# A change to a kernel

A Trainium2 kernel in raw Bass. Each change is traced through the code before it is run; then its result is given, and at the end why.

## The inputs

From the reference program:

~~~python
kernel_name = 'mk_metaformer_d1_conv_nchw1024_r4_504821'
~~~

The reference program's inputs, by name, type and shape:

~~~text
x: float32 [8, 256, 16, 16]
L0_conv_w1: float32 [8, 8]
L0_conv_b1: float32 [8]
L0_conv_gn_gamma: float32 [8]
L0_conv_gn_beta: float32 [8]
L0_conv_w_dw: float32 [8, 1, 3, 3]
L0_conv_b_dw: float32 [8]
L0_conv_w_pw: float32 [8, 8]
L0_conv_b_pw: float32 [8]
L0_conv_w_fp: float32 [8, 8]
L0_conv_b_fp: float32 [8]
L0_ffn_Wg: float32 [256, 8]
L0_ffn_W1: float32 [8, 256, 1024]
L0_ffn_b1: float32 [8, 1024]
L0_ffn_W2: float32 [8, 1024, 256]
L0_ffn_b2: float32 [8, 256]
~~~

## The kernel

This version passes the check below. Parts that the changes do not touch are left out, as marked.

~~~python
from contextlib import ExitStack
import numpy as np
import concourse.bass as bass
from concourse import mybir
ALU = mybir.AluOpType
ACT = mybir.ActivationFunctionType
AX_X = mybir.AxisListType.X
F32 = mybir.dt.float32
F16 = mybir.dt.float16
I32 = mybir.dt.int32
U32 = mybir.dt.uint32
P = 128
B, C, H, W = 8, 256, 16, 16
PX = H * W
NTOK = B * PX
NBLK = NTOK // P
CG = 8
HALVES = C // P
NT = B * HALVES
PAD = H + 2
KW = W // 2 + 1
NF = H * KW
NMIX = 2 * NF + H + W
TAPS = 3
E, F, TOP_K = 8, 1024, 2
DC, FC = C // P, F // P
SLOTS_MOST = NTOK * TOP_K
TILES = SLOTS_MOST // P + E - 1
# ... lines 29 to 35 stand in the diff
NSTG = 2
UNROLL = 4
# ... lines 38 to 41 left out
def _columns(widths):
    at, out = 0, {}
    for name, n in widths:
# ... lines 45 to 54 stand in the diff
def build(nc, x_tok, x_chan, const, const16, params, w1, w2, b2, out):
    with ExitStack() as ctx:
        def sb(name, shape, dt=F32):
            return ctx.enter_context(nc.sbuf_tensor(name, shape, dt))
        def sem(name):
            return ctx.enter_context(nc.semaphore(name))
        xn_rows = nc.dram_tensor("xn_rows", [TROWS, 2 * C], F16, kind="Internal").ap()
# ... lines 62 to 65 left out
        x_cm = late[:, 0:NT * PX].rearrange("p (t n) -> p t n", n=PX)
# ... lines 67 to 71 left out
        b2f = late[:, o:o + E * C]
        b2hi = late[:, o + E * C:o + E * C * 3 // 2].bitcast(F16)
        o += NT * PX
        mag = late[:, o:o + NT * NF].rearrange("p (t n) -> p t n", n=NF)
# ... lines 76 to 79 left out
        xt = sb("xt", [P, NBLK, C])
        fb = sb("fb", [P, 6144])
        cst = sb("cst", [P, NCONST])
        c16 = sb("c16", [P, NC16], F16)
        par = sb("par", [P, NPAR])
        b2c = sb("b2c", [P, E * C], F16)
        def view(at, n, dt=F32):
            v = fb[:, at:at + n]
# ... lines 88 to 103 stand in the diff
        hhi = view(3584, F, F16).rearrange("p (s n) -> p s n", s=2)
        hlo = view(4608, F, F16).rearrange("p (s n) -> p s n", s=2)
# ... lines 106 to 110 left out
        eps_c, eps_g = eps[:, 0:1], eps[:, 1:2]
# ... lines 112 to 115 left out
        prow = sb("prow", [P, 16 * CG])
        pcol = sb("pcol", [P, 32])
        wgc = sb("wgc", [P, HALVES, E])
# ... lines 119 to 127 left out
        s2r = sb("s2r", [NT, 4, P])
# ... lines 129 to 132 left out
        bias = sb("bias", [P, NT])
        fm = sb("fm", [P, NT, H])
        tmv = sb("tmv", [P, NBLK, 2])
# ... lines 136 to 143 stand in the diff
        slot = sb("slot", [P, NBLK, E])
# ... lines 145 to 157 stand in the diff
        def h_ps(s):
            return ps[:, 1 + 2 * s:3 + 2 * s, :].rearrange("p b n -> p (b n)")
        def y_ps(s):
            return ps[:, 5 + s, :]
        const_in = sem("const_in")
        x_in = [sem(f"x_in{i}") for i in range(4)]
        stg_in = [sem(f"stg_in{i}") for i in range(NSTG)]
        raw_in = [sem(f"raw_in{i}") for i in range(2 * (E - EARLY))]
        b2_in = sem("b2_in")
        b2_step = sem("b2_step")
        xcm_in = sem("xcm_in")
        spare_set = sem("spare_set")
        t_out = sem("t_out")
        xn_out = [sem(f"xn_out{i}") for i in range(2)]
# ... lines 172 to 175 left out
        dve_step = sem("dve_step")
        pad_zero = sem("pad_zero")
# ... lines 178 to 183 left out
        var_t = sem("var_t")
        dev_t = sem("dev_t")
        tr_done = sem("tr_done")
        tr_copied = sem("tr_copied")
        dft_done = sem("dft_done")
        sq_done = sem("sq_done")
        mag_done = sem("mag_done")
        root_done = sem("root_done")
        fm_done = sem("fm_done")
        rf_done = sem("rf_done")
        gate_mm = sem("gate_mm")
        gate_sig = sem("gate_sig")
# ... lines 196 to 199 left out
        exp_in = sem("exp_in")
        exp_done = sem("exp_done")
# ... lines 202 to 205 left out
        map_done = sem("map_done")
# ... lines 207 to 209 left out
        t_done = sem("t_done")
        xn_done = sem("xn_done")
        xhi_done = sem("xhi_done")
        xlo_done = sem("xlo_done")
        logit_mm = sem("logit_mm")
        logit_done = sem("logit_done")
        sigl_done = sem("sigl_done")
        sel_done = sem("sel_done")
        prefix_mm = sem("prefix_mm")
        hot_done = sem("hot_done")
        table_mm = sem("table_mm")
        table_done = sem("table_done")
        b2_done = sem("b2_done")
        b2_zero = sem("b2_zero")
# ... lines 224 to 237 left out
        def wpiece(n, part):
            at = (n // 2) * EXPERT
            if n % 2 == 0:
                return wt[:, at + part * PIECE:at + (part + 1) * PIECE]
            return wt[:, at + 2 * PIECE:at + EXPERT].rearrange("p (f v d) -> p f v d", f=FC, v=2)[:, :, part, :]
# ... lines 243 to 248 stand in the diff
        w2_dram = w2.rearrange("e (c p) d -> e p c d", p=P)
        out_rows = out[0:NTOK, :].rearrange("(k p) c -> p k c", p=P)
        xn_dram = xn_rows[0:NTOK, :].rearrange("(k p) c -> p k c", p=P)
        x_dram = x_tok.rearrange("(k p) c -> p k c", p=P)
        col = lambda name, k=0: par[:, PAR[name].start + k:PAR[name].start + k + 1]
        cc = lambda name: cst[:, CONST[name]]
# ... lines 255 to 265 left out
        def _(sp):
# ... lines 267 to 274 left out
            sp.wait_ge(b2_zero, 2)
            sp.dma_start(xn_rows[NTOK:TROWS, :], zrow).then_inc(spare_set, 16)
            sp.dma_start(out[NTOK:TROWS, :], zrow.bitcast(F32)).then_inc(spare_set, 16)
            def load(n, arrived):
                src = (w1_dram if n % 2 == 0 else w2_dram)[n // 2]
                dst = raw(n).rearrange("p (c f) -> p c f", c=DC if n % 2 == 0 else FC)
                sp.dma_start(dst, src).then_inc(arrived, 16)
# ... lines 282 to 326 stand in the diff
                if n == 0:
                    pool.wait_ge(b2_done, 1)
                pool.wait_ge(scaled_done, n // 2 + 1)
# ... lines 330 to 336 stand in the diff
                    pool.wait_ge(tr_copied, B)
                g.tensor_tensor(
                    out=gated[:, t].rearrange("p (h w) -> p h w", w=W), in0=xln_pad[:, t, 1:1 + H, 1:1 + W],
                    in1=sg[:, t, 0:H].unsqueeze(2).broadcast_to([P, H, W]), op=ALU.mult).then_inc(gate_row, 1)
            for u in range(NT // 2):
                if u == 0:
                    pool.wait_ge(fm_done, 1)
                if u >= 2:
                    pool.wait_ge(map_done, u - 1)
                for s in range(2):
                    t = 2 * u + s
                    g.tensor_tensor(
# ... lines 349 to 356 stand in the diff
            pool.wait_ge(spare_set, 32)
            pool.wait_ge(t_out, 16 * B)
            for s in range(2):
                pool.wait_ge(xn_out[s], 16 * (B // 2))
# ... lines 361 to 397 left out
        def _(act):
            pieces = [0]
            def split_hi():
                n = pieces[0]
                pieces[0] += 1
                if n < 2 * EARLY:
                    act.wait_ge(stg_in[n % NSTG], 16 * (n // NSTG + 1))
                else:
                    act.wait_ge(raw_in[n - 2 * EARLY], 16)
                k = n - 2 * EARLY
                if k >= NSTG:
                    act.wait_ge(lo_odd if k % 2 else lo_done, n // 2)
                elif k >= 0:
                    act.wait_ge(logit_mm, 1)
                    act.wait_ge(zt_done, B)
                nc.scalar.activation(wpiece(n, 0), staged(n), ACT.Copy, scale=WS).then_inc(hi_done, 1)
# ... lines 414 to 427 stand in the diff
                    act.wait_ge(var_c, b + 3)
                    deviation(rstd[:, 2 * b + 4:2 * b + 6], mv[:, 2 * b + 4:2 * b + 6, 1], eps_c, dev_c)
                act.wait_ge(tr_done, b + 1)
                nc.scalar.activation(inner(2 * b, 2), ps[:, b % 2, :].rearrange("p (t h w) -> p t h w", t=2, w=W),
                                     ACT.Copy).then_inc(tr_copied, 1)
                for t in (2 * b, 2 * b + 1):
                    act.wait_ge(dft_done, t + 1)
                    if t >= 2:
# ... lines 436 to 452 stand in the diff
            act.wait_ge(gate_mm, 1)
            for g in range(2):
                n = NT // 2
# ... lines 456 to 470 stand in the diff
                    if t == 0:
                        act.wait_ge(coef_done, 5)
                    if t >= 2:
                        act.wait_ge(z_done, t - 1)
                    nc.scalar.activation(sig[:, t % 2, :], ps[:, WB[u % 2], (t % 2) * PX:(t % 2 + 1) * PX],
                                         ACT.Sigmoid, bias=bias[:, t:t + 1]).then_inc(sig_done, 1)
            def rows_hi(b):
                for k in (2 * b, 2 * b + 1):
                    act.wait_ge(xn_done, k + 1)
# ... lines 480 to 501 stand in the diff
                i, s = UNROLL * j + n, n % 2
                e = act.value_load(texp[0:1, bass.ds(i, 1)], min_val=0, max_val=E - 1)
# ... lines 504 to 514 left out
        def _(pe):
# ... lines 516 to 546 left out
            def taps(u):
                if u >= 2:
                    pe.wait_ge(shift_done, u - 1)
                for k in range(TAPS):
                    m = pe.matmul(ps[0:96, QB[u % 2], :], tapw[:, k, :],
                                  xln_pad[:, 2 * u:2 * u + 2, 1:1 + H, k:k + W],
                                  start=(k == 0), stop=(k == TAPS - 1))
                m.then_inc(taps_mm, 1)
            def rest(u):
# ... lines 556 to 562 stand in the diff
                for t in (2 * u, 2 * u + 1):
                    pe.wait_ge(coef_done, t + 1 if t < 4 else t + 2)
                    m = pe.matmul(ps[:, WB[u % 2], (t % 2) * PX:(t % 2 + 1) * PX], coefw[:, t % 4, :], gated[:, t, :],
# ... lines 566 to 585 stand in the diff
                for k in range(2):
                    for a in range(HALVES):
                        m = pe.transpose(ps[:, 2 + b % 2, (2 * k + a) * P:(2 * k + a + 1) * P],
                                         z[:, 2 * b + a, k * P:(k + 1) * P], ident)
# ... lines 590 to 604 stand in the diff
                back(b)
            pe.wait_ge(sel_done, 1)
# ... lines 607 to 610 left out
            for k in range(NBLK):
                n = NBLK - k
                m = pe.matmul(pre[:, k + 1:NBLK + 1, :], ones16,
# ... lines 614 to 625 stand in the diff
            pe.wait_ge(hi_done, 2 * E)
# ... lines 627 to 672 left out
                    pe.matmul(y_ps(s)[:, 0:C], c16[:, C16["bias"]], b2c[:, bass.ds(e2 * C, C)],
                              start=False, stop=True).then_inc(l2_mm, 1)
# ... lines 675 to 680 left out
        def _(dve):
            v = nc.vector
            steps = [0]
            def link(ins):
                steps[0] += 1
                ins.then_inc(dve_step, 1)
                dve.wait_ge(dve_step, steps[0])
            def split_lo(n):
                dve.wait_ge(hi_done, n + 1)
                v.scalar_tensor_tensor(out=wpiece(n, 1), in0=staged(n), scalar=WS, in1=wpiece(n, 0),
                                       op0=ALU.mult, op1=ALU.subtract).then_inc(lo_odd, 1)
            def diag(dst, row):
# ... lines 693 to 706 stand in the diff
                for k in (2 * b, 2 * b + 1):
                    ins = v.bn_stats(bn6[:, k, :], xt[:, k, :])
                link(ins)
                for k in (2 * b, 2 * b + 1):
                    ins = v.bn_aggr(mv[:, k, :], bn6[:, k, :])
                ins.then_inc(var_c, 1)
            def norm_c(b):
                dve.wait_ge(dev_c, b + 1)
                link(v.reciprocal(rstd[:, 2 * b:2 * b + 2], rstd[:, 2 * b:2 * b + 2]))
                for k in (2 * b, 2 * b + 1):
                    ins = v.tensor_scalar(xln_tok[:, k, :], xt[:, k, :], mv[:, k, 0:1], rstd[:, k:k + 1],
                                          ALU.subtract, ALU.mult)
                ins.then_inc(ln_done, 1)
            def power(t):
                dve.wait_ge(sq_done, t + 1)
                if t == 0:
# ... lines 723 to 732 stand in the diff
            link(v.tensor_scalar(s1row, e1, pcol[:, 2:3], None, ALU.mult))
            v.tensor_tensor(out=prow[:, 3 * CG:4 * CG], in0=s1row, in1=par[:, PAR["wpw"]], op=ALU.mult)
            link(v.tensor_tensor(out=prow[:, 4 * CG:5 * CG], in0=s1row, in1=cc("own"), op=ALU.mult))
# ... lines 736 to 764 left out
                power(2 * (b - 2) + 1)
# ... lines 766 to 772 stand in the diff
            v.tensor_tensor(out=r3[:, :, 0:1], in0=tot[:, :].unsqueeze(2), in1=rc[:, :, H - 1:H], op=ALU.subtract)
            v.tensor_tensor(out=r3[:, :, 2:3], in0=tot[:, :].unsqueeze(2), in1=rc[:, :, 0:1], op=ALU.subtract)
            for n, c in ((0, W - 1), (1, 0)):
                v.tensor_copy(q3[:, :, 1, n:n + 1], rc[:, :, H + c:H + c + 1])
                for d, r in ((0, H - 1), (2, 0)):
                    ins = v.tensor_tensor(out=q3[:, :, d, n:n + 1], in0=rc[:, :, H + c:H + c + 1],
# ... lines 779 to 788 left out
            def gate(t):
                dve.wait_ge(gate_row, t + 1)
                gv = gated[:, t].rearrange("p (h w) -> p h w", w=W)
                v.tensor_tensor(out=gv, in0=gv, in1=sg[:, t, H:H + W].unsqueeze(1).broadcast_to([P, H, W]),
                                op=ALU.mult).then_inc(gated_done, 1)
            dve.wait_ge(small_mm, 2)
            logits = ps[0:NT, 5, 128:256].rearrange("p (g c) -> p g c", c=CG)
            row = lambda n: s2r[:, n, :].rearrange("p (g c) -> p g c", c=CG)
# ... lines 797 to 806 stand in the diff
                    dve.wait_ge(gated_done, t)
                    v.bn_stats(gbn6[:, t - 1, :], gated[:, t - 1, :])
            dve.wait_ge(gated_done, NT)
            link(v.bn_stats(gbn6[:, NT - 1, :], gated[:, NT - 1, :]))
# ... lines 811 to 816 stand in the diff
            link(v.reciprocal(s2s[:, 0, :], s2s[:, 1, :]))
            v.tensor_tensor(out=row(2), in0=row(1), in1=wide(0), op=ALU.mult).then_inc(small_ready, 1)
# ... lines 819 to 826 left out
            v.tensor_scalar(bterm[:, :], bterm[:, :], pcol[:, 15:16], None, ALU.add).then_inc(small_ready, 1)
            def weigh(t):
                if t >= 4:
                    dve.wait_ge(map_done, t // 2 - 1)
                v.tensor_scalar(coefw[:, t % 4, :], cc("blocks"), coef[:, t:t + 1], None, ALU.mult).then_inc(coef_done, 1)
            dve.wait_ge(dve_step, steps[0])
            for t in range(4):
# ... lines 834 to 839 stand in the diff
                                in1=sig[:, t % 2, :].rearrange("p (h w) -> p h w", w=W), op=ALU.mult).then_inc(z_done, 1)
            def add_x(b):
                dve.wait_ge(zt_done, b + 1)
                v.tensor_tensor(out=xt[:, 2 * b:2 * b + 2, :], in0=ps[:, 2 + b % 2, :].rearrange("p (k c) -> p k c", c=C),
                                in1=xt[:, 2 * b:2 * b + 2, :], op=ALU.add).then_inc(t_done, 1)
            def stats_t(b):
                dve.wait_ge(t_done, b + 1)
                for k in (2 * b, 2 * b + 1):
                    ins = v.bn_stats(bn6[:, k, :], xt[:, k, :])
                link(ins)
# ... lines 850 to 901 stand in the diff
            link(v.tensor_tensor(out=over, in0=cnt[:, :].unsqueeze(2).broadcast_to([P, E, NBLK]),
# ... lines 903 to 905 left out
            link(v.tensor_tensor(out=low, in0=cc("before").rearrange("p (e j) -> p e j", j=E),
                                 in1=tcnt[:, 0, :].unsqueeze(1).broadcast_to([P, E, E]), op=ALU.mult))
# ... lines 908 to 914 left out
            for a in range(TOP_K):
                v.tensor_tensor(out=picked[:, a, 0], in0=pick[:, a], in1=slot[:, :, :], op=ALU.mult)
                ins = v.tensor_tensor(out=picked[:, a, 1], in0=pick[:, a], in1=sgl[:, :, :], op=ALU.mult)
            link(ins)
            link(v.tensor_reduce(out=psum_pick[:, :, :, :].rearrange("p a v k -> p (a v k)"),
                                 in_=picked.rearrange("p a v k e -> p (a v k) e"), axis=AX_X, op=ALU.add))
# ... lines 921 to 951 stand in the diff
                if n >= 2:
# ... lines 953 to 986 left out
def _constants():
# ... lines 988 to 993 left out
    resize = np.zeros((CG, H))
    np.add.at(resize, (lo, np.arange(H)), 1 - (pos - lo))
# ... lines 996 to 1006 stand in the diff
    n = np.arange(NF)
# ... lines 1008 to 1011 left out
    dft = np.concatenate([cos[quarter], cos[(quarter - 4) % 16]], 1) / np.sqrt(PX)
    dft = np.concatenate([dft, px[:, None] // W == np.arange(H), px[:, None] % W == np.arange(W)], 1)
    c[:, CONST["dft"]] = dft.reshape(DC, P, NMIX).transpose(1, 0, 2).reshape(P, -1)
    h = np.zeros((P, NC16), np.float16)
    h[:, C16["ident"]] = np.eye(P)
# ... lines 1017 to 1022 stand in the diff
    from concourse.bass_utils import run_bass_kernel_spmd
# ... lines 1024 to 1027 left out
    par = np.zeros((P, NPAR), np.float32)
# ... lines 1029 to 1054 left out
~~~

## The check

Each version is built for the chip and then run in the instruction-level simulator with its race detector on. The run must end, and the outputs must be finite and agree with the reference within bounds. A version can fail by a data race, a semaphore race, a deadlock, NaN or inf, wrong values, a read of memory that it has not written, or a refusal by the build. The simulator fills memory that was never written with NaN and refuses most reads of bytes that still belong to an earlier tile.

## Change 1, to the kernel above

~~~diff
--- before.py
+++ after.py
@@ -29,7 +29,8 @@
 TCOL = TILES + 1
 TROWS = NTOK + P
 EPS_C, EPS_G = 1e-6, 1e-5
-XS, WS, HS = 64.0, 256.0, 16.0
+XS, WS, HS, GS = 64.0, 256.0, 16.0, 16384.0
+LOW = -3e38
 PIECE = DC * F
 EXPERT = 4 * PIECE
 EARLY = 4
@@ -45,10 +46,10 @@
         out[name] = slice(at, at + n)
         at += n
     return out, at
-CONST, NCONST = _columns([("ident", P), ("blocks", P), ("resize", H), ("own", CG), ("iota", P),
-                          ("tiles", TCOL), ("before", E * E), ("steps", NBLK), ("token", NBLK),
-                          ("spare", 1), ("spread", P), ("dft", DC * NMIX)])
-C16, NC16 = _columns([("ident", P), ("earlier", P), ("ones", P), ("bias", P)])
+CONST, NCONST = _columns([("ident", P), ("blocks", P), ("resize", H), ("own", CG),
+                          ("tiles", TCOL), ("before", E * E), ("steps", NBLK), ("token", NBLK), ("rev", E),
+                          ("spare", 1), ("minusrow", 1), ("spread", P), ("dft", DC * NMIX)])
+C16, NC16 = _columns([("ident", P), ("earlier", P), ("ones", P), ("bias", P), ("iota", P), ("tiles", TCOL)])
 PAR, NPAR = _columns([("w1", CG), ("wpw", CG), ("wdw", 9), ("b1", 1), ("gamma", 1), ("beta", 1),
                       ("bdw", 1), ("bpw", 1), ("bfp", 1), ("betarow", CG), ("wfp", CG * CG),
                       ("bpwrow", P), ("wg", HALVES * E), ("b1e", E * FC)])
@@ -88,16 +89,16 @@
             return v if dt is F32 else v.bitcast(dt)
         tapw = view(1024, TAPS * 96).rearrange("p (k m) -> p k m", m=96)
         coefw = view(1312, 4 * P).rearrange("p (t m) -> p t m", m=P)
-        shifted = view(1824, 2 * 512).rearrange("p (s n) -> p s n", s=2)
+        shifted = [view(at, 512) for at in (1824, 2336, 0, 512)]
         rf = view(2848, 2 * 512).rearrange("p (s n) -> p s n", s=2)
         sq = view(3872, 2 * 2 * NF).rearrange("p (s n) -> p s n", s=2)
         sig = view(4448, 2 * PX).rearrange("p (s n) -> p s n", s=2)
         xn = view(4960, 2 * C).rearrange("p (s n) -> p s n", s=2)
         xrow = view(0, 1024, F16).rearrange("p (b k n) -> p b k n", b=2, k=2)
-        cmp_gt = view(1152, NBLK * E * E).rearrange("p (k e j) -> p k e j", e=E, j=E)
-        cmp_eq = view(2176, NBLK * E * E).rearrange("p (k e j) -> p k e j", e=E, j=E)
-        pay = view(3200, 2 * NBLK * 2 * TCOL).rearrange("p (a k v i) -> p a k v i", a=2, k=NBLK, v=2)
-        hot = xt[:, :, :].rearrange("p k c -> p (k c)").rearrange("p (a k r) -> p a k r", a=2, r=P)
+        eq = view(1152, NBLK * E).rearrange("p (k e) -> p k e", e=E)
+        rest = view(1280, NBLK * E).rearrange("p (k e) -> p k e", e=E)
+        pay = view(2400, 2 * NBLK * 4 * TCOL // 2, F16).rearrange("p (k v i) -> p k v i", v=4, i=TCOL)
+        hot = xt[:, :, :].rearrange("p k c -> p (k c)")[:, 0:NTOK].bitcast(F16).rearrange("p (k r) -> p k r", r=P)
         xg = view(0, UNROLL * C, F16).rearrange("p (s n) -> p s n", s=UNROLL)
         xT = view(1024, 512, F16).rearrange("p (s n) -> p s n", s=2)
         hid = view(1536, 2 * F).rearrange("p (s n) -> p s n", s=2)
@@ -136,8 +137,8 @@
         trs = sb("trs", [P, NBLK])
         trs64 = sb("trs64", [P, NBLK])
         lg = sb("lg", [P, NBLK, E])
+        best = sb("best", [P, 2, NBLK])
         sgl = sb("sgl", [P, NBLK, E])
-        rank = sb("rank", [P, NBLK, E])
         sel16 = sb("sel16", [P, NBLK, E], F16)
         cnt = sb("cnt", [P, E])
         tcnt = sb("tcnt", [P, 3, E])
@@ -145,13 +146,15 @@
         pick = view(1664, 2 * NBLK * E).rearrange("p (a k e) -> p a k e", a=2, k=NBLK)
         psum_pick = sb("picked", [P, 2, 2, NBLK])
         sloti = sb("sloti", [P, 3, 2, NBLK], I32)
-        slotf = sb("slotf", [P, 3, 2, NBLK])
+        place16 = sb("place16", [P, 4, 2, NBLK], F16)
+        tok16 = sb("tok16", [P, NBLK], F16)
         texpf = view(1920, TCOL * E).rearrange("p (i e) -> p i e", e=E)
         texpc = sb("texpc", [P, TCOL])
         texp = sb("texp", [P, TCOL], I32)
         idx = sb("idx", [P, TCOL], I32)
         idxc = sb("idxc", [P, UNROLL + 2], I32)
         gates = sb("gates", [P, TCOL])
+        found = sb("found", [P, TCOL])
         ps = ctx.enter_context(nc.psum_tensor("ps", [P, 8, 512], F32))
         QB, WB = [6, 7], [0, 1]
         xT_ps = ps[:, 0, 0:256].bitcast(F16)
@@ -243,6 +246,8 @@
         def raw(n):
             k = n - 2 * EARLY
             return stg[:, n % NSTG, :] if k < 0 else late[:, (k + NSTG) * PIECE:(k + NSTG + 1) * PIECE]
+        def slot_of(u):
+            return u if u < 4 else u % 2
         def staged(n):
             return raw(n) if n % 2 == 0 else raw(n).rearrange("p (f d) -> p f d", f=FC)
         w1_dram = w1.rearrange("e (c p) f -> e p c f", p=P)
@@ -282,45 +287,46 @@
             def free(n):
                 sp.wait_ge(hi_done, n + 1)
                 sp.wait_ge(lo_odd if n % 2 else lo_done, n // 2 + 1)
-            for n in range(2 * EARLY):
-                if n >= NSTG:
-                    free(n - NSTG)
+            def load_after(n):
+                free(n - NSTG)
                 load(n, stg_in[n % NSTG])
-                if n == NSTG:
-                    sp.wait_ge(dft_done, NT)
-                    sp.wait_ge(tr_done, B)
-                    sp.dma_start(x_cm, x_chan.rearrange("b (a p) n -> p (b a) n", p=P)).then_inc(xcm_in, 16)
+            for n in range(NSTG):
+                load(n, stg_in[n])
+            load_after(2)
+            sp.wait_ge(dft_done, NT)
+            sp.wait_ge(tr_done, B)
+            sp.dma_start(x_cm, x_chan.rearrange("b (a p) n -> p (b a) n", p=P)).then_inc(xcm_in, 16)
+            load_after(3)
+            load_after(4)
+            def rows_out(b):
+                sp.wait_ge(xhi_done, 2 * b + 2)
+                sp.wait_ge(xlo_done, 2 * b + 2)
+                sp.dma_start(xn_dram[:, 2 * b:2 * b + 2, :], xrow[:, b % 2]).then_inc(xn_out[b % 2], 16)
+            for b in range(B):
+                sp.wait_ge(t_done, b + 1)
+                sp.dma_start(out_rows[:, 2 * b:2 * b + 2, :], xt[:, 2 * b:2 * b + 2, :]).then_inc(t_out, 16)
+                if b < 3:
+                    load_after(5 + b)
+                elif b < 7:
+                    rows_out(b - 3)
             for n in range(2 * E - NSTG, 2 * E):
                 free(n - 2 * (E - EARLY))
                 load(n, raw_in[n - 2 * EARLY])
-            for b in range(B + 2):
-                if b < B:
-                    sp.wait_ge(t_done, b + 1)
-                    sp.dma_start(out_rows[:, 2 * b:2 * b + 2, :], xt[:, 2 * b:2 * b + 2, :]).then_inc(t_out, 16)
-                if b >= 2:
-                    sp.wait_ge(xhi_done, 2 * b - 2)
-                    sp.wait_ge(xlo_done, 2 * b - 2)
-                    sp.dma_start(xn_dram[:, 2 * b - 4:2 * b - 2, :], xrow[:, b % 2]).then_inc(xn_out[b % 2], 16)
-                if b == B - 1:
-                    sp.wait_ge(logit_mm, 1)
-                    for k in range(2 * (E - EARLY) - NSTG):
-                        load(2 * EARLY + k, raw_in[k])
+            sp.wait_ge(logit_mm, 1)
+            for n in range(2 * EARLY, 2 * E - NSTG):
+                load(n, raw_in[n - 2 * EARLY])
+            for b in range(4, B):
+                rows_out(b)
         @block.gpsimd
         def _(pool):
             nc.gpsimd.memset(late[:, NBLK * C:NBLK * C + NT * PAD * PAD], 0.0).then_inc(pad_zero, 1)
             nc.gpsimd.memset(b2c[:, :], 0.0).then_inc(b2_zero, 1)
             nc.gpsimd.memset(zrow, 0.0).then_inc(b2_zero, 1)
-            nc.gpsimd.memset(shifted[0:96], 0.0).then_inc(pad_zero, 1)
+            nc.gpsimd.memset(fb[:, 1824:2848], 0.0)
+            nc.gpsimd.memset(fb[:, 0:1024], 0.0).then_inc(pad_zero, 1)
             g = nc.gpsimd
-            pool.wait_ge(b2_in, 32)
-            pool.wait_ge(b2_zero, 2)
             pool.wait_ge(pad_zero, 2)
-            g.tensor_scalar(b2c[0:1, :], b2f[0:1, :], WS, None, ALU.mult).then_inc(b2_step, 1)
-            pool.wait_ge(b2_step, 1)
-            g.tensor_scalar(b2hi[32:33, :], b2f[32:33, :], WS, None, ALU.mult).then_inc(b2_step, 1)
             pool.wait_ge(b2_step, 2)
-            g.tensor_scalar(b2f[32:33, :], b2f[32:33, :], WS, None, ALU.mult).then_inc(b2_step, 1)
-            pool.wait_ge(b2_step, 3)
             g.tensor_tensor(out=b2c[32:33, :], in0=b2f[32:33, :], in1=b2hi[32:33, :], op=ALU.subtract)\
                 .then_inc(b2_done, 1)
             def split_lo(n):
@@ -330,7 +336,6 @@
                 g.tensor_tensor(out=wpiece(n, 1), in0=staged(n), in1=wpiece(n, 0), op=ALU.subtract)\
                     .then_inc(lo_done, 1)
             split_lo(0)
-            split_lo(2)
             for t in range(NT):
                 pool.wait_ge(gate_sig, t // CG + 1)
                 if t == 0:
@@ -349,8 +354,8 @@
                         out=rf[:, u % 2, s * PX:(s + 1) * PX].rearrange("p (i j) -> p i j", j=W),
                         in0=cc("resize").unsqueeze(2).broadcast_to([P, H, W]),
                         in1=fm[:, t, :].unsqueeze(1).broadcast_to([P, H, W]), op=ALU.mult).then_inc(rf_done, 1)
-                if u in (1, 3):
-                    split_lo(3 + u)
+                if u in (1, 3, 7):
+                    split_lo({1: 2, 3: 4, 7: 6}[u])
             for n in range(2 * EARLY, 2 * E, 2):
                 split_lo(n)
             pool.wait_ge(table_done, 1)
@@ -414,14 +419,14 @@
                 if n % 2 == 0:
                     act.wait_ge(hi_done, n + 1)
                     nc.scalar.activation(raw(n), raw(n), ACT.Copy, scale=WS).then_inc(scaled_done, 1)
-            act.wait_ge(exp_in, 1)
-            nc.scalar.activation(prow[:, 2 * CG:3 * CG], prow[:, CG:2 * CG], ACT.Exp).then_inc(exp_done, 1)
             def deviation(dst, var, eps, done):
                 nc.scalar.activation(dst, var, ACT.Sqrt, bias=eps[:, 0:1]).then_inc(done, 1)
             act.wait_ge(eps_set, 1)
             for b in range(2):
                 act.wait_ge(var_c, b + 1)
                 deviation(rstd[:, 2 * b:2 * b + 2], mv[:, 2 * b:2 * b + 2, 1], eps_c, dev_c)
+            act.wait_ge(exp_in, 1)
+            nc.scalar.activation(prow[:, 2 * CG:3 * CG], prow[:, CG:2 * CG], ACT.Exp).then_inc(exp_done, 1)
             act.wait_ge(pad_zero, 2)
             for b in range(B):
                 if b + 2 < B:
@@ -436,17 +441,24 @@
                         act.wait_ge(mag_done, t - 1)
                     nc.scalar.activation(rc[:, t, :], ps[:, 2 + t % 2, 2 * NF:NMIX], ACT.Copy)
                     nc.scalar.activation(sq[:, t % 2, :], ps[:, 2 + t % 2, 0:2 * NF], ACT.Square).then_inc(sq_done, 1)
-                if b % 2 == 1 and b > 1:
+                if b == 1:
+                    act.wait_ge(b2_in, 32)
+                    act.wait_ge(b2_zero, 2)
+                    nc.scalar.activation(b2c[0:1, :], b2f[0:1, :], ACT.Copy, scale=WS)
+                    nc.scalar.activation(b2hi[32:33, :], b2f[32:33, :], ACT.Copy, scale=WS).then_inc(b2_step, 1)
+                    act.wait_ge(b2_step, 1)
+                    nc.scalar.activation(b2f[32:33, :], b2f[32:33, :], ACT.Copy, scale=WS).then_inc(b2_step, 1)
+                if b in (3, 4):
                     split_hi()
             def shift(u):
                 act.wait_ge(taps_mm, u + 1)
-                if u >= 2:
-                    act.wait_ge(map_done, u - 1)
+                if u >= 4:
+                    act.wait_ge(map_done, u - 3 if u < 6 else u - 1)
                 for r in range(TAPS):
                     q = slice(32 * r, 32 * r + 32)
                     src, dst, n = max(r - 1, 0), max(1 - r, 0), H - abs(r - 1)
                     a = nc.scalar.activation(
-                        shifted[q, u % 2, :].rearrange("p (t h w) -> p t h w", t=2, w=W)[:, :, dst:dst + n, :],
+                        shifted[slot_of(u)][q, :].rearrange("p (t h w) -> p t h w", t=2, w=W)[:, :, dst:dst + n, :],
                         ps[q, QB[u % 2], :].rearrange("p (t h w) -> p t h w", t=2, w=W)[:, :, src:src + n, :],
                         ACT.Copy)
                 a.then_inc(shift_done, 1)
@@ -456,15 +468,15 @@
                 nc.scalar.activation(sg[:, g * n:(g + 1) * n, :],
                                      ps[:, 4, g * 256:(g + 1) * 256].rearrange("p (t n) -> p t n", t=n),
                                      ACT.Sigmoid, bias=col("b1"), scale=1.0 / H).then_inc(gate_sig, 1)
+            act.wait_ge(exp_in, 2)
+            nc.scalar.activation(s2r[:, 1, :], s2r[:, 0, :], ACT.Exp).then_inc(exp_done, 1)
             act.wait_ge(mag_done, NT)
             nc.scalar.activation(mag, mag, ACT.Sqrt).then_inc(root_done, 1)
-            shift(0)
-            shift(1)
-            split_hi()
+            for u in range(4):
+                shift(u)
             act.wait_ge(var_g, 1)
             deviation(grs[:, :], gmv[:, :, 1], eps_g, dev_g)
-            act.wait_ge(exp_in, 2)
-            nc.scalar.activation(s2r[:, 1, :], s2r[:, 0, :], ACT.Exp).then_inc(exp_done, 1)
+            split_hi()
             def sigmoids(u):
                 act.wait_ge(map_done, u + 1)
                 for t in (2 * u, 2 * u + 1):
@@ -480,22 +492,32 @@
                     if k % 2 == 0 and b >= 2:
                         act.wait_ge(xn_out[b % 2], 16 * (b // 2))
                     nc.scalar.activation(xrow[:, b % 2, k % 2, 0:C], xn[:, k % 2, :], ACT.Copy).then_inc(xhi_done, 1)
-            for u in range(B + 4):
-                if u + 2 < B:
-                    shift(u + 2)
-                if u < B:
-                    sigmoids(u)
-                if u in (3, 5, 7, 9):
-                    act.wait_ge(var_t, u - 1)
-                    for n in (u - 3, u - 2):
-                        deviation(trs[:, 2 * n:2 * n + 2], tmv[:, 2 * n:2 * n + 2, 1], eps_g, dev_t)
+            def deviations(u):
+                act.wait_ge(var_t, u - 1)
+                for n in (u - 3, u - 2):
+                    deviation(trs[:, 2 * n:2 * n + 2], tmv[:, 2 * n:2 * n + 2, 1], eps_g, dev_t)
+            for u in range(B):
+                sigmoids(u)
+                if u in (0, 1, 4, 5):
+                    shift(u + 4 if u < 2 else u + 2)
+                if u in (3, 5, 7):
+                    deviations(u)
                 if u >= 4:
                     rows_hi(u - 4)
-                if u < 4:
+                if u in (1, 2, 3, 5, 6):
                     split_hi()
+            deviations(B + 1)
+            rows_hi(4)
             act.wait_ge(logit_done, 1)
             nc.scalar.activation(sgl[:, :, :], lg[:, :, :], ACT.Sigmoid).then_inc(sigl_done, 1)
-            for _ in range(2 * (E - EARLY)):
+            split_hi()
+            rows_hi(5)
+            for _ in range(3):
+                split_hi()
+            rows_hi(6)
+            split_hi()
+            rows_hi(7)
+            for _ in range(3):
                 split_hi()
             act.wait_ge(table_done, 1)
             def step(j, n):
@@ -556,7 +578,7 @@
                 if u >= 2:
                     pe.wait_ge(sig_done, 2 * u - 2)
                 pe.wait_ge(shift_done, u + 1)
-                pe.matmul(ps[:, WB[u % 2], :], cst[0:96, CONST["spread"]], shifted[0:96, u % 2, :],
+                pe.matmul(ps[:, WB[u % 2], :], cst[0:96, CONST["spread"]], shifted[slot_of(u)][0:96, :],
                           start=True, stop=False)
                 pe.wait_ge(rf_done, 2 * u + 2)
                 pe.matmul(ps[:, WB[u % 2], :], wfpd[:, :], rf[:, u % 2, :], start=False, stop=False)
@@ -566,20 +588,25 @@
                                   start=False, stop=(t % 2 == 1))
                 m.then_inc(map_done, 1)
             taps(0)
-            taps(1)
             pe.wait_ge(small_ready, 3)
             pe.matmul(ps[0:NT, 5, 128:256], dwm[:, :], wpwd[:, :], start=True, stop=False)
             pe.matmul(ps[0:NT, 5, 128:256], ones_row[0:1, 0:NT],
                       par[0:1, PAR["bpwrow"]], start=False, stop=True).then_inc(small_mm, 1)
-            taps(2)
-            taps(3)
+            for u in range(1, 4):
+                taps(u)
+            pe.wait_ge(xcm_in, 16)
+            pe.wait_ge(gate_sig, 2)
+            for k in range(NBLK):
+                for a in range(HALVES):
+                    pe.matmul(ps[:, 4, k * E:(k + 1) * E], x_cm[:, k // 2 * 2 + a, k % 2 * P:(k % 2 + 1) * P],
+                              wgc[:, a, :], start=(k == 0 and a == 0), stop=False, skip_group_check=True)
+            for u in range(4, 6):
+                taps(u)
             pe.wait_ge(small_ready, 4)
             pe.transpose(ps[:, 5, 256:256 + NT], s2r[:, 2, :], ident[0:NT, 0:NT]).then_inc(small_mm, 1)
             pe.wait_ge(small_ready, 5)
             pe.matmul(ps[:, 5, 288:288 + NT], cc("blocks"), bterm[:, :], start=True, stop=True).then_inc(small_mm, 1)
             def back(b):
-                if b == 0:
-                    pe.wait_ge(xcm_in, 16)
                 if b >= 2:
                     pe.wait_ge(t_done, b - 1)
                 pe.wait_ge(z_done, 2 * b + 2)
@@ -590,15 +617,15 @@
                 m.then_inc(zt_done, 1)
                 for k in range(2):
                     o = (2 * b + k) * E
-                    for n, (src, a) in enumerate([(x_cm, 0), (x_cm, 1), (z, 0), (z, 1)]):
-                        m = pe.matmul(ps[:, 4, o:o + E], src[:, 2 * b + a, k * P:(k + 1) * P], wgc[:, a, :],
-                                      start=(n == 0), stop=(n == 3))
+                    for a in range(HALVES):
+                        m = pe.matmul(ps[:, 4, o:o + E], z[:, 2 * b + a, k * P:(k + 1) * P], wgc[:, a, :],
+                                      start=False, stop=(a == HALVES - 1), skip_group_check=True)
                 if b == B - 1:
                     m.then_inc(logit_mm, 1)
             for u in range(NT // 2):
                 rest(u)
-                if u + 4 < NT // 2:
-                    taps(u + 4)
+                if 1 <= u < 3:
+                    taps(u + 5)
                 if u >= 2:
                     back(u - 2)
             for b in range(B - 2, B):
@@ -614,12 +641,11 @@
                               sel16[:, k:k + 1, :].broadcast_to([P, n, E]), start=False, stop=(k == NBLK - 1),
                               skip_group_check=True)
             m.then_inc(prefix_mm, 1)
-            table = ps[:, 7, 0:2 * TCOL]
-            for a in range(2):
-                pe.wait_ge(hot_done, a + 1)
-                for k in range(NBLK):
-                    m = pe.matmul(table, hot[:, a, k, :], pay[:, a, k].rearrange("p v i -> p (v i)"),
-                                  start=(a == 0 and k == 0), stop=(a == 1 and k == NBLK - 1))
+            table = ps[:, 7, 0:4 * TCOL]
+            pe.wait_ge(hot_done, 1)
+            for k in range(2 * NBLK):
+                m = pe.matmul(table, hot[:, k, :], pay[:, k].rearrange("p v i -> p (v i)"),
+                              start=(k == 0), stop=(k == 2 * NBLK - 1))
             m.then_inc(table_mm, 1)
             pe.wait_ge(table_done, 1)
             pe.wait_ge(b2_done, 1)
@@ -693,14 +719,10 @@
                 return v.tensor_tensor(out=dst.rearrange("p (g c) -> p g c", c=CG),
                                        in0=cc("blocks").rearrange("p (g c) -> p g c", c=CG),
                                        in1=row.unsqueeze(1).broadcast_to([P, P // CG, CG]), op=ALU.mult)
-            dve.wait_ge(const_in, 48)
             v.memset(eps_c, EPS_C)
             v.memset(eps_g, EPS_G).then_inc(eps_set, 1)
             v.memset(ones_row[:, :], 1.0)
             v.memset(w1d[:, :], 1.0 / C).then_inc(small_ready, 1)
-            s1row, e1, m1 = prow[:, 0:CG], prow[:, 2 * CG:3 * CG], pcol[:, 0:1]
-            link(v.tensor_reduce(out=m1, in_=par[:, PAR["betarow"]], axis=AX_X, op=ALU.max))
-            v.tensor_scalar(prow[:, CG:2 * CG], par[:, PAR["betarow"]], m1, None, ALU.subtract).then_inc(exp_in, 1)
             def stats_c(b):
                 if b % 2 == 0:
                     dve.wait_ge(x_in[b // 2], 16)
@@ -723,10 +745,15 @@
                     dve.wait_ge(spare_set, 32)
                 v.scalar_tensor_tensor(out=mag[:, t, :], in0=sq[:, t % 2, 0:NF], scalar=TINY, in1=sq[:, t % 2, NF:2 * NF],
                                        op0=ALU.max, op1=ALU.add).then_inc(mag_done, 1)
-            for b in range(3):
+            for b in range(2):
                 stats_c(b)
-            for b in range(2):
-                norm_c(b)
+            norm_c(0)
+            stats_c(2)
+            norm_c(1)
+            dve.wait_ge(const_in, 48)
+            s1row, e1, m1 = prow[:, 0:CG], prow[:, 2 * CG:3 * CG], pcol[:, 0:1]
+            link(v.tensor_reduce(out=m1, in_=par[:, PAR["betarow"]], axis=AX_X, op=ALU.max))
+            v.tensor_scalar(prow[:, CG:2 * CG], par[:, PAR["betarow"]], m1, None, ALU.subtract).then_inc(exp_in, 1)
             dve.wait_ge(exp_done, 1)
             link(v.tensor_reduce(out=pcol[:, 1:2], in_=e1, axis=AX_X, op=ALU.add))
             link(v.reciprocal(pcol[:, 2:3], pcol[:, 1:2]))
@@ -766,7 +793,6 @@
             for b in (B - 2, B - 1):
                 power(2 * b)
                 power(2 * b + 1)
-            split_lo(1)
             dve.wait_ge(tr_copied, B)
             link(v.tensor_reduce(out=tot[:, :], in_=rc[:, :, 0:H], axis=AX_X, op=ALU.add))
             v.tensor_copy(r3[:, :, 1:2], tot[:, :].unsqueeze(2))
@@ -797,10 +823,6 @@
             wide = lambda n: s2s[:, n, :].unsqueeze(2).broadcast_to([NT, P // CG, CG])
             link(v.tensor_reduce(out=s2s[:, 0, :], in_=logits, axis=AX_X, op=ALU.max))
             v.tensor_tensor(out=row(0), in0=logits, in1=wide(0), op=ALU.subtract).then_inc(exp_in, 1)
-            split_lo(3)
-            dve.wait_ge(root_done, 1)
-            v.tensor_reduce(out=fm[:, :, :], in_=mag.rearrange("p t (i j) -> p t i j", j=KW), axis=AX_X,
-                            op=ALU.add).then_inc(fm_done, 1)
             for t in range(NT):
                 gate(t)
                 if t > 0:
@@ -811,6 +833,9 @@
             for t in range(NT):
                 ins = v.bn_aggr(gmv[:, t, :], gbn6[:, t, :])
             ins.then_inc(var_g, 1)
+            dve.wait_ge(root_done, 1)
+            v.tensor_reduce(out=fm[:, :, :], in_=mag.rearrange("p t (i j) -> p t i j", j=KW), axis=AX_X,
+                            op=ALU.add).then_inc(fm_done, 1)
             dve.wait_ge(dev_g, 1)
             dve.wait_ge(exp_done, 2)
             link(v.tensor_reduce(out=s2s[:, 1, :], in_=row(1), axis=AX_X, op=ALU.add))
@@ -834,6 +859,7 @@
                 weigh(t)
             dve.wait_ge(small_mm, 4)
             v.tensor_scalar(bias[:, :], ps[:, 5, 288:288 + NT], col("bfp"), None, ALU.add).then_inc(coef_done, 1)
+            split_lo(1)
             def apply_gate(t):
                 dve.wait_ge(sig_done, t + 1)
                 v.tensor_tensor(out=z[:, t, :].rearrange("p (h w) -> p h w", w=W), in0=inner(t, 1)[:, 0],
@@ -850,52 +876,62 @@
                 for k in (2 * b, 2 * b + 1):
                     ins = v.bn_aggr(tmv[:, k, :], bn6[:, k, :])
                 ins.then_inc(var_t, 1)
+            def invert(b, n):
+                dve.wait_ge(dev_t, b + n)
+                at = slice(2 * b, 2 * (b + n))
+                link(v.reciprocal(trs[:, at], trs[:, at]))
+                link(v.tensor_scalar(trs64[:, at], trs[:, at], XS, None, ALU.mult))
             def norm_t(b):
-                dve.wait_ge(dev_t, b + 1)
-                link(v.reciprocal(trs[:, 2 * b:2 * b + 2], trs[:, 2 * b:2 * b + 2]))
-                link(v.tensor_scalar(trs64[:, 2 * b:2 * b + 2], trs[:, 2 * b:2 * b + 2], XS, None, ALU.mult))
                 for k in (2 * b, 2 * b + 1):
                     if k >= 2:
                         dve.wait_ge(xlo_done, k - 1)
                         dve.wait_ge(xhi_done, k - 1)
                     v.tensor_scalar(xn[:, k % 2, :], xt[:, k, :], tmv[:, k, 0:1], trs64[:, k:k + 1],
                                     ALU.subtract, ALU.mult).then_inc(xn_done, 1)
+            def rows_lo(b):
                 for k in (2 * b, 2 * b + 1):
                     dve.wait_ge(xhi_done, k + 1)
                     v.tensor_tensor(out=xrow[:, b % 2, k % 2, C:2 * C], in0=xn[:, k % 2, :],
                                     in1=xrow[:, b % 2, k % 2, 0:C], op=ALU.subtract).then_inc(xlo_done, 1)
-            for b in range(B + 4):
+            for b in range(B + 2):
                 if b < B:
                     apply_gate(2 * b)
                     apply_gate(2 * b + 1)
                 if b + 2 < B:
                     weigh(2 * b + 4)
                     weigh(2 * b + 5)
-                if 2 <= b < B + 2:
+                if b >= 2:
                     add_x(b - 2)
                     stats_t(b - 2)
-                if b >= 4:
+                if 4 <= b < B:
+                    invert(b - 4, 1)
                     norm_t(b - 4)
-                if b in (1, 3):
-                    split_lo(4 + b)
+                    rows_lo(b - 4)
+                if b in (2, 4, 7):
+                    split_lo({2: 3, 4: 5, 7: 7}[b])
+            invert(4, 2)
+            norm_t(4)
+            invert(6, 2)
             dve.wait_ge(logit_mm, 1)
-            lgv = lg[:, :, :]
-            link(v.tensor_tensor(out=lgv, in0=ps[:, 4, 0:NBLK * E].rearrange("p (k e) -> p k e", e=E),
+            link(v.tensor_tensor(out=lg[:, :, :], in0=ps[:, 4, 0:NBLK * E].rearrange("p (k e) -> p k e", e=E),
                                  in1=trs[:, :].unsqueeze(2).broadcast_to([P, NBLK, E]), op=ALU.mult))
-            dve.wait_ge(dve_step, steps[0])
-            mine = lgv.unsqueeze(3).broadcast_to([P, NBLK, E, E])
-            other = lgv.unsqueeze(2).broadcast_to([P, NBLK, E, E])
-            v.tensor_tensor(out=cmp_eq, in0=other, in1=mine, op=ALU.is_equal).then_inc(logit_done, 1)
-            v.tensor_tensor(out=cmp_gt, in0=other, in1=mine, op=ALU.is_gt)
-            dve.wait_ge(logit_done, 1)
-            link(v.tensor_tensor(out=cmp_eq.rearrange("p k e j -> p k (e j)"), in0=cmp_eq.rearrange("p k e j -> p k (e j)"),
-                                 in1=cc("before").unsqueeze(1).broadcast_to([P, NBLK, E * E]), op=ALU.mult))
-            link(v.tensor_tensor(out=cmp_gt, in0=cmp_gt, in1=cmp_eq, op=ALU.add))
-            link(v.tensor_reduce(out=rank[:, :, :], in_=cmp_gt, axis=AX_X, op=ALU.add))
-            v.tensor_scalar(sel16[:, :, :], rank[:, :, :], float(TOP_K), None, ALU.is_lt).then_inc(sel_done, 1)
+            spread = lambda x: x.unsqueeze(2).broadcast_to([P, NBLK, E])
+            rev = cc("rev").unsqueeze(1).broadcast_to([P, NBLK, E])
+            source = lg
             for a in range(TOP_K):
-                v.tensor_scalar(pick[:, a], rank[:, :, :], float(a), None, ALU.is_equal)
-            split_lo(2 * EARLY + 1)
+                link(v.tensor_reduce(out=best[:, 0, :], in_=source[:, :, :], axis=AX_X, op=ALU.max))
+                link(v.tensor_tensor(out=eq, in0=source[:, :, :], in1=spread(best[:, 0, :]), op=ALU.is_equal))
+                link(v.tensor_tensor(out=eq, in0=eq, in1=rev, op=ALU.mult))
+                link(v.tensor_reduce(out=best[:, 1, :], in_=eq, axis=AX_X, op=ALU.max))
+                link(v.tensor_tensor(out=pick[:, a], in0=rev, in1=spread(best[:, 1, :]), op=ALU.is_equal))
+                if a == 0:
+                    source = rest
+                    v.scalar_tensor_tensor(out=rest[:, :, :], in0=pick[:, 0], scalar=LOW, in1=lg[:, :, :],
+                                           op0=ALU.mult, op1=ALU.add).then_inc(logit_done, 1)
+                    dve.wait_ge(logit_done, 1)
+            v.tensor_tensor(out=sel16[:, :, :], in0=pick[:, 0], in1=pick[:, 1], op=ALU.add).then_inc(sel_done, 1)
+            rows_lo(4)
+            norm_t(5)
             dve.wait_ge(prefix_mm, 1)
             link(v.tensor_copy(cnt[:, :], ps[:, 5, NBLK * E:(NBLK + 1) * E]))
             over = view(2176, E * NBLK).rearrange("p (e k) -> p e k", k=NBLK)
@@ -921,31 +957,46 @@
             link(v.tensor_copy(sloti[:, 0], psum_pick[:, :, 0, :]))
             v.tensor_scalar(sloti[:, 1], sloti[:, 0], 7, None, ALU.arith_shift_right)
             link(v.tensor_scalar(sloti[:, 2], sloti[:, 0], P - 1, None, ALU.bitwise_and))
-            v.tensor_copy(slotf[:, 0], sloti[:, 1])
-            link(v.tensor_copy(slotf[:, 1], sloti[:, 2]))
-            link(v.tensor_tensor(out=slotf[:, 2], in0=cc("token").unsqueeze(1).broadcast_to([P, 2, NBLK]),
-                                 in1=slotf[:, 1], op=ALU.subtract))
+            v.tensor_copy(place16[:, 0], sloti[:, 2])
+            v.tensor_copy(place16[:, 1], sloti[:, 1])
+            v.tensor_copy(tok16[:, :], cc("token"))
+            link(v.tensor_scalar(place16[:, 2], psum_pick[:, :, 1, :], GS, None, ALU.mult))
+            link(v.scalar_tensor_tensor(out=place16[:, 3], in0=psum_pick[:, :, 1, :], scalar=GS, in1=place16[:, 2],
+                                        op0=ALU.mult, op1=ALU.subtract))
             split_lo(2 * EARLY + 3)
             dve.wait_ge(t_out, 16 * B)
+            flat = lambda n: place16[:, n].rearrange("p a k -> p (a k)")
+            by_tile = lambda x: x.unsqueeze(2).broadcast_to([P, 2 * NBLK, TCOL])
+            v.tensor_tensor(out=hot, in0=c16[:, C16["iota"]].unsqueeze(1).broadcast_to([P, 2 * NBLK, P]),
+                            in1=flat(0).unsqueeze(2).broadcast_to([P, 2 * NBLK, P]), op=ALU.is_equal)
+            link(v.tensor_tensor(out=pay[:, :, 0, :], in0=c16[:, C16["tiles"]].unsqueeze(1).broadcast_to([P, 2 * NBLK, TCOL]),
+                                 in1=by_tile(flat(1)), op=ALU.is_equal))
             for a in range(TOP_K):
-                v.tensor_tensor(out=hot[:, a], in0=cc("iota").unsqueeze(1).broadcast_to([P, NBLK, P]),
-                                in1=slotf[:, 1, a, :].unsqueeze(2).broadcast_to([P, NBLK, P]), op=ALU.is_equal)
-                link(v.tensor_tensor(out=pay[:, a, :, 0, :], in0=cc("tiles").unsqueeze(1).broadcast_to([P, NBLK, TCOL]),
-                                     in1=slotf[:, 0, a, :].unsqueeze(2).broadcast_to([P, NBLK, TCOL]), op=ALU.is_equal))
-                link(v.tensor_tensor(out=pay[:, a, :, 1, :], in0=pay[:, a, :, 0, :],
-                                     in1=psum_pick[:, a, 1, :].unsqueeze(2).broadcast_to([P, NBLK, TCOL]), op=ALU.mult))
-                v.tensor_tensor(out=pay[:, a, :, 0, :], in0=pay[:, a, :, 0, :],
-                                in1=slotf[:, 2, a, :].unsqueeze(2).broadcast_to([P, NBLK, TCOL]), op=ALU.mult)\
-                    .then_inc(hot_done, 1)
+                half = slice(a * NBLK, (a + 1) * NBLK)
+                v.tensor_tensor(out=pay[:, half, 1, :], in0=pay[:, half, 0, :],
+                                in1=tok16[:, :].unsqueeze(2).broadcast_to([P, NBLK, TCOL]), op=ALU.mult)
+            for n in (2, 3):
+                ins = v.tensor_tensor(out=pay[:, :, n, :], in0=pay[:, :, 0, :], in1=by_tile(flat(n)), op=ALU.mult)
+            ins.then_inc(hot_done, 1)
+            rows_lo(5)
+            norm_t(6)
             link(v.tensor_tensor(out=texpf[:, :, :], in0=cc("tiles").unsqueeze(2).broadcast_to([P, TCOL, E]),
                                  in1=tcnt[:, 2, :].unsqueeze(1).broadcast_to([P, TCOL, E]), op=ALU.is_ge))
             link(v.tensor_reduce(out=texpc[:, :], in_=texpf[:, :, :], axis=AX_X, op=ALU.add))
             v.tensor_scalar(texp[:, :], texpc[:, :], float(E - 1), None, ALU.min)
+            rows_lo(6)
+            norm_t(7)
             split_lo(2 * EARLY + 5)
+            rows_lo(7)
+            dve.wait_ge(table_mm, 1)
+            value = lambda n: ps[:, 7, n * TCOL:(n + 1) * TCOL]
+            v.tensor_scalar(gates[:, :], value(2), 1.0 / (GS * WS * HS), None, ALU.mult)
+            link(v.tensor_scalar(found[:, :], value(1), cc("spare"), None, ALU.add))
+            link(v.scalar_tensor_tensor(out=gates[:, :], in0=value(3), scalar=1.0 / (GS * WS * HS), in1=gates[:, :],
+                                        op0=ALU.mult, op1=ALU.add))
+            v.scalar_tensor_tensor(out=idx[:, :], in0=value(0), scalar=cc("minusrow"), in1=found[:, :],
+                                   op0=ALU.mult, op1=ALU.add).then_inc(table_done, 1)
             split_lo(2 * EARLY + 7)
-            dve.wait_ge(table_mm, 1)
-            v.tensor_scalar(idx[:, :], ps[:, 7, 0:TCOL], cc("spare"), None, ALU.add)
-            v.tensor_scalar(gates[:, :], ps[:, 7, TCOL:2 * TCOL], 1.0 / (WS * HS), None, ALU.mult).then_inc(table_done, 1)
             def rows_T(j, n):
                 i, s = UNROLL * j + n, n % 2
                 dve.wait_ge(xT_mm, i + 1)
@@ -996,11 +1047,12 @@
     np.add.at(resize, (np.minimum(lo + 1, CG - 1), np.arange(H)), pos - lo)
     c[:, CONST["resize"]] = resize[p % CG] / KW
     c[:, CONST["own"]] = p[:, None] % CG == np.arange(CG)
-    c[:, CONST["iota"]] = p[None, :]
     c[:, CONST["tiles"]] = np.arange(TCOL)
     c[:, CONST["before"]] = (np.arange(E)[None, :] < np.arange(E)[:, None]).ravel()
     c[:, CONST["steps"]] = P * np.arange(NBLK)
     c[:, CONST["token"]] = P * np.arange(NBLK)[None, :] + p[:, None] - NTOK
+    c[:, CONST["rev"]] = E - np.arange(E)
+    c[:, CONST["minusrow"]] = -p[:, None]
     c[:, CONST["spare"]] = NTOK + p[:, None]
     c[:, CONST["spread"]] = p[:, None] % 32 == p[None, :] // CG
     px = np.arange(PX)
@@ -1017,6 +1069,8 @@
     h[:, C16["earlier"]] = p[:, None] < p[None, :]
     h[:, C16["ones"]] = 1
     h[:, C16["bias"]] = HS
+    h[:, C16["iota"]] = p[None, :]
+    h[:, C16["tiles"]] = np.arange(TCOL)
     return c, h
 def kernel(**inputs):
     import concourse.bacc as bacc
~~~

### Trace

1. Hunks in order.
   - Constants: GS, LOW, new columns of cst and c16.
   - Views: shifted becomes four slots in fb, cmp_gt/cmp_eq become eq/rest, pay moves to 2400 in F16, hot halves.
   - Tensors: best, place16, tok16 and found come; rank and slotf go.
   - SP: loads interleaved with out and xn stores.
   - Pool: b2 scaling leaves, split_lo moves.
   - ACT: b2 scaling arrives; Exp, shift, split_hi and rows_hi are reordered.
   - PE: logits in bank 4 are split into an early x_cm half and a late z half; taps reordered; one table group.
   - DVE: stats, fm, split_lo, norm_t/rows_lo, top-2, table payload and idx are reordered or rewritten.

2. SBUF size. rank (512 B) and slotf (384 B) leave. best 128, place16 256, tok16 32, found 160 and c16's 168 F16 columns (336 B) come. cst loses 128 columns of iota and gains 9. The total shrinks.

3. Four shift slots. Does any slot get rewritten while read? shift(0..3) use slots 0..3 fresh. shift(4) writes slot 0, last read by rest(0), and waits `map_done` 1; shift(5) waits 2. shift(6) reuses slot 0 after rest(4), waiting 5; shift(7) waits 6. Slots 2 and 3 lie at fb 0..1023, which is xrow. The first xrow write is rows_hi(0) at ACT u=4, after sigmoids(4) waited `map_done` 5, so rest(2) and rest(3) have read. Both memsets of fb precede the second pad_zero increment on the Pool queue, and that increment needs every core's completion.

4. b2 scaling on ACT. Pool now blocks on `pool.wait_ge(b2_step, 2)` before gating. ACT reaches it at b == 1, needing tr_done, dft_done and mag_done from PE and DVE; the printed producers of those need from Pool only the pad and b2_zero memsets, issued earlier. No cycle. b2f is scaled in place only after b2_step 1, when b2hi is complete.

5. Logits in bank 4. The only `start` is at k=0, a=0, after gate_sig 2 when the sigmoid reads of bank 4 are over. As the Trainium skill's PSUM page states, that clears the bits of the whole bank on the quadrants written, so other columns first overwrite, then add. back(b) adds z with start=False. The value is right. The write of wgc is in lines left out, so whether small_ready 3 covers it cannot be read here.

6. Startup. ACT does deviation for b=0,1 before waiting exp_in 1; DVE runs stats_c(0), stats_c(1), norm_c(0), stats_c(2), norm_c(1), then posts exp_in. No mutual wait. Later ACT waits exp_in 2 before root_done; DVE posts it after small_mm 2, and PE issues that after taps(0) alone. It closes.

7. split_hi count. ACT calls it at b=3,4 (n=0,1), after dev_g (n=2), at u=1,2,3,5,6 (n=3..7), then n=8 after sgl, 9..11 after rows_hi(5), 12 after rows_hi(6), 13..15 after rows_hi(7). Sixteen in all.

8. Weight loop, early trips. load_after(2) needs hi_done 1 and lo_done 1: Pool split_lo(0). load_after(3) needs lo_odd 1: DVE split_lo(1) after bias. load_after(4) needs lo_done 2: Pool split_lo(2) at u=1, fed by ACT n=2. load_after(5) needs lo_odd 2: DVE split_lo(3) at b=2, fed by hi n=3 at ACT u=1. load_after(7) needs lo_odd 3: split_lo(5) at b=4. free(7) needs lo_odd 4: split_lo(7) at b=7, fed by n=7 at u=6. These all advance, and lo_odd stands at 4.

9. Middle rows. rows_hi(2) waits xn_out[0] 16 from rows_out(0) at SP b=3, which needs t_done 4 and xlo_done 2, both available by DVE b=5. rows_hi(4) waits xn_out[0] 32 from rows_out(2) at SP b=5. deviations at u=3,5,7 and 9 cover n=0..7, and invert(4,2), invert(6,2) wait dev_t 6 and 8. These close.

10. Weight loop, late trips. ACT after sgl: n=8 has k=0 and waits raw_in[0], logit_mm and zt_done; rows_hi(5) follows DVE norm_t(5). n=9 has k=1, the same kind of wait. n=10 has k=2: `act.wait_ge(lo_odd if k % 2 else lo_done, n // 2)` gives lo_done 5, supplied by Pool split_lo(8). n=11 has k=3: lo_odd >= 5.

11. Who raises lo_odd to 5? Each DVE split_lo adds one. The calls in the changed DVE stream are 1, then 3, 5, 7 in the dictionary, then `split_lo(2 * EARLY + 3)`, `+ 5` and `+ 7`, that is 11, 13, 15. The old stream had 1, 3, 5, 7, 9, 11, 13, 15. The hunk carries `-            split_lo(2 * EARLY + 1)`, and no added line brings piece 9 back. The left-out lines are the same in both versions, and a second piece 9 there would have been a ninth call in the old list of eight odd pieces.

12. Can piece 11 supply the fifth increment? split_lo(11) begins with `dve.wait_ge(hi_done, n + 1)`, so hi_done 12. That is the increment of ACT's split_hi(11), which is queued behind lo_odd 5. lo_odd is 4. ACT waits on DVE and DVE on ACT. DVE gets there: sel_done, rows_lo(4), which needs xhi_done 10 from rows_hi(4), norm_t(5), prefix_mm 1, then the slot arithmetic. Nothing else increments lo_odd. Every schedule stops here: table_done is never posted, so Pool and PE stand as well.

13. Remaining places. Top-2 by max, reversed index and LOW breaks ties to the lower expert, and rest is finite. pay covers fb 2400..4959, ending where xn starts. hot takes xt blocks 0..7, while norm_t(6), norm_t(7) read blocks 12..15. idx reads one PSUM tensor, with found in SBUF. No earlier fault appears.

14. Weighing. The unseen wgc write is only a possibility; the missing split_lo(9) is certain. The forecast is a stall with ACT at split_hi(11) on lo_odd 5 and DVE at split_lo(11) on hi_done 12.

Verdict before the run: it deadlocks (chance of passing: 4 in 100).

### Result

The version deadlocked.

~~~text
DeadlockException: Deadlock detected!
simulate(): machine quiescent with 52 timeline(s) still parked — deadlock:
  core 0 I-133: parked on SemWait { wait: SyncWait { sync_type: semaphore, id: 163, ant_name: Some("xlo_done"), wait_mode: sem_ge_imm, wait_value: Some(12), wait_reg: None }, receive_overhead_ns: 0 }
  core 0 I-1894: parked on SemWait { wait: SyncWait { sync_type: semaphore, id: 169, ant_name: Some("hot_done"), wait_mode: sem_ge_imm, wait_value: Some(1), wait_reg: None }, receive_overhead_ns: 29 }
~~~

## Trying a fix

Steps 11 and 12 found this fault. Without `split_lo(2 * EARLY + 1)`, DVE blocks at piece 11 before `hot_done` 1. `xlo_done` stands at 10, so SP's `rows_out(5)` parks on 12. The missing call must follow `norm_t(5)`, because ACT's piece 9 follows `rows_hi(5)`.

~~~diff
--- before.py
+++ after.py
@@ -933,4 +933,5 @@
             rows_lo(4)
             norm_t(5)
+            split_lo(2 * EARLY + 1)
             dve.wait_ge(prefix_mm, 1)
             link(v.tensor_copy(cnt[:, :], ps[:, 5, NBLK * E:(NBLK + 1) * E]))
~~~

`split_lo(9)` needs `hi_done` 10, which ACT reaches after `rows_hi(5)`, fed by `norm_t(5)`. It raises `lo_odd` to 5, so pieces 11, 13 and 15 can follow with 5, 6 and 7, and the odd calls number eight again. No tensor is added. The remaining risk is a race or wrong value in the rewritten table path or the left-out `wgc` write; the printed waits show none. Chance of passing: 85 in 100.

The patched version passed the check.

The run confirms that `split_lo(2 * EARLY + 1)` closes the stall, with the rest of the change kept; no hunk was tested alone, and the patched version was not run on a chip. The patch cures the fault. DVE's work after `prefix_mm` now also follows `hi_done` 10, as it did before the change, where piece 9's call stood ahead of the same wait. Directly before `split_lo(2 * EARLY + 3)` the call would also precede piece 11's wait.

## Why change 1 failed

The rule comes from the code: where each call adds one, as on `lo_odd`, a wait needs as many calls before it as its value. Before the change, piece 9's call stood on DVE ahead of piece 11's. The restored call also writes the low half of piece 9. A chip would hang as well (not run), since nothing else raises `lo_odd`.

The trace in hindsight. The forecast was right, and steps 11 and 12 decided it by counting the odd calls and finding the circular wait.

Step 12 is false in "table_done is never posted, so Pool and PE stand": PE stands earlier, on `hot_done` 1. Pool stands in `split_lo(12)`, on `scaled_done` 7, where the even pieces 0 to 10 give 6.

Step 6 leaves a wait out in "after taps(0) alone": `pe.wait_ge(small_ready, 3)` stands between `taps(0)` and those matmuls.

Steps 4 and 5 rested partly on left-out lines. The patched version, which adds one line, shows that neither the b2 order nor the early logits fails the check.

To carry over. When calls that each raise a semaphore are moved about a queue, list the indices called before and after, and compare their number with every wait on that semaphore.
